# A change to a kernel

A Trainium2 kernel in Tile. Each change is traced through the code before it is run; then its result is given, and at the end why.

## The inputs

From the reference program:

~~~python
kernel_name = 'mk_adj_preln_d4_adj_64_1405c8'
~~~

The reference program's inputs, by name, type and shape:

~~~text
x: float32 [8, 2048, 64]
adj: float32 [2048, 2048]
L0_gnn_embedding: float32 [2048, 16]
L0_gnn_weight: float32 [16, 3, 64, 64]
L0_gnn_bias: float32 [16, 64]
L1_gnn_intervention_value: float32 [1, 64]
L1_gnn_W1: float32 [64, 128]
L1_gnn_b1: float32 [64]
L1_gnn_W2: float32 [64, 64]
L1_gnn_b2: float32 [64]
L2_gnn_w_nl: float32 [64, 2]
L2_gnn_b_nl: float32 [64]
L2_gnn_w_out: float32 [64, 64]
L2_gnn_b_out: float32 [64]
L3_gnn_a: float32 [128, 1]
~~~

## The kernel

This version passes the check below. Parts that the changes do not touch are left out, as marked.

~~~python
from contextlib import ExitStack, nullcontext
import concourse.bass as bass
import concourse.tile as tile
from concourse import mybir
from concourse.masks import make_identity
from concourse._compat import with_exitstack
F32 = mybir.dt.float32
F32R = mybir.dt.float32r
BF16 = mybir.dt.bfloat16
I32 = mybir.dt.int32
U8 = mybir.dt.uint8
AF = mybir.ActivationFunctionType
ALU = mybir.AluOpType
AX = mybir.AxisListType
EPS = 1e-5
ALPHA = 0.2
THRESHOLD = 0.5
INV_SQRT2 = 2.0 ** -0.5
KR, QE, CAP = 80.0, 50.0, 26.0
def kernel_body(tc: tile.TileContext, *args):
    nc = tc.nc
    with tc.tile_pool(name="flagp", bufs=1) as flagp:
        flag = flagp.tile([1, 1], I32, name="flag")
        uniform_path(tc, flag, *args)
        other = nc.values_load(flag[0:1, 0:1], min_val=0, max_val=1)
        with tc.If(other > 0):
            general_path(tc, *args)
@with_exitstack
def uniform_path(
# ... lines 30 to 36 left out
    bias: bass.AP,
    iv: bass.AP,
    w1: bass.AP,
    b1: bass.AP,
# ... lines 41 to 48 left out
):
    nc = tc.nc
    P = 128
    B, N, C = x.shape
    NP = B // 2
    NCH = N // P
    NB = N // 512
    D, K = weight.shape[0], weight.shape[1]
    DG = 512 // C
    G2 = 2 * NCH
    dram = ctx.enter_context(tc.tile_pool(name="dram", bufs=1, space=bass.MemoryType.DRAM))
    pro, prx = ExitStack(), ExitStack()
    psums = [pro.enter_context(tc.tile_pool(name="psump", bufs=1, space=bass.MemoryType.PSUM))]
    consts = ctx.enter_context(tc.tile_pool(name="consts", bufs=1))
    adjp = ctx.enter_context(tc.tile_pool(name="adjp", bufs=1))
    small = ctx.enter_context(tc.tile_pool(name="small", bufs=2))
    work = ctx.enter_context(tc.tile_pool(name="work", bufs=2))
    BT = adjp.tile([P, NCH, N], F32R, name="BT")
    xs = [dram.tile([P, NCH, 2 * C], F32, name=f"xs{p}") for p in range(NP)]
    hs = [dram.tile([P, NCH, 2 * C], F32, name=f"hs{p}") for p in range(NP)]
    crowD = dram.tile([1, N], F32, name="crowD")
    biasD = dram.tile([P, NCH, C], F32, name="biasD")
    t1D = dram.tile([P, N], F32, name="t1D")
    MD = dram.tile([N, N], BF16, name="MD")
    def bank(tag, name):
        return psums[-1].tile([P, 512], F32, tag=tag, name=name)
    def keep_warm(tag, times):
        warm = bank(tag, "warm")
        for _ in range(times):
            nc.tensor.matmul(warm[:, :P], ones, ones, start=True, stop=True)
    def block(tag, name, bufs):
        return work.tile([P, 4, 2 * C], F32, tag=tag, name=name, bufs=bufs)
    ident = consts.tile([P, P], F32, name="ident")
    nc.gpsimd.memset(ident, 0.0)
    order = [nc.gpsimd.affine_select(
        out=ident, in_=ident, compare_op=ALU.not_equal, fill=1.0, base=0,
        pattern=[[-1, P]], channel_multiplier=1,
    )]
    ones = consts.tile([P, P], F32, name="ones")
    nc.vector.memset(ones, 1.0)
    mhalf = consts.tile([P, 8], F32, name="mhalf")
    nc.gpsimd.memset(mhalf, -0.5)
    def part(nb):
        return slice(4 * nb, 4 * nb + 4)
    def rows_of(a, m):
        return a.rearrange("(b p t) n -> b t p n", p=P, t=4)[m // 4, m % 4]
    def runs_of(a, p, nb):
        return a[2 * p:2 * p + 2].rearrange("e (b p t) c -> b p e (t c)", p=P, t=4)[nb]
    def runs(acc):
        return acc.rearrange("p j f -> p (j f)").rearrange("p (e r) -> p e r", e=2)
    def nodes(acc):
        return acc.rearrange("p j f -> p (j f)").rearrange("p (e j c) -> p j e c", e=2, c=C)
    def load_x(layer, p, nb, queue=nc.sync):
        acc = block("acc", f"acc_{layer}_{p}_{nb}", 2)
        fill_x(acc, layer, p, nb, queue)
        return acc
    def fill_x(acc, layer, p, nb, queue=nc.sync):
        if layer == 0:
            return queue.dma_start(runs(acc), runs_of(x, p, nb))
        return queue.dma_start(acc, xs[p][:, part(nb), :])
    def load_h(p, nb, name, pool):
        t = pool.tile([P, 4, 2 * C], F32, tag="hb", name=f"hb_{name}", bufs=2 if lastp else 3)
        (nc.sync if lastp else nc.scalar).dma_start(t, hs[p][:, part(nb), :])
        return t
    def load_crow(nb, name, tag="crow"):
        t = work.tile([P, 512], F32, tag=tag, name=f"crow_{name}", bufs=2)
        nc.sync.dma_start(t, crowD[:, nb * 512:(nb + 1) * 512].to_broadcast([P, 512]))
        return t
    def groups(t):
        return t.rearrange("p j (b c) -> p (j b) c", b=2)
    def split(t):
        return t.rearrange("p j (b c) -> p j b c", b=2)
    def each(t):
        return t.rearrange("p (j b) -> p j b", b=2)
# ... lines 123 to 126 left out
    def norm_stages(xt, name, done, out_):
        z = block("z", f"z_{name}", 3)
        g = groups(z)
        mean = small.tile([P, 8], F32, name="mean")
        nc.vector.tensor_reduce(each(mean), nodes(xt), axis=AX.X, op=ALU.add)
        for e in range(2):
            firsts.append(nc.vector.scalar_tensor_tensor(
                split(z)[:, :, e], each(mean)[:, :, e, None].to_broadcast([P, 4, C]), -1.0 / C,
                nodes(xt)[:, :, e], op0=ALU.mult, op1=ALU.add
            ))
        sq = block("sq", f"sq_{name}", 1)
        squares.append(nc.scalar.activation(sq, z, AF.Square))
        yield
        var = small.tile([P, 8], F32, name="var", bufs=3)
        nc.vector.tensor_reduce(var, groups(sq), axis=AX.X, op=ALU.add)
        variances.append(
            nc.vector.tensor_scalar(var, var, 1.0 / C, EPS, op0=ALU.mult, op1=ALU.add)
        )
        rstd = small.tile([P, 8], F32, name="rstd", bufs=3)
        powers.append(nc.gpsimd.tensor_tensor(rstd, var, mhalf, op=ALU.pow))
        yield
        h = z if out_ is None else out_
        scales.append(nc.vector.scalar_tensor_tensor(
            groups(h), g, 0.0, rstd[:, :, None].to_broadcast([P, 8, C]), op0=ALU.max, op1=ALU.mult
        ))
        done(h)
        yield
    def norm_relu(xt, name, done, out_=None):
        n = norm_stages(xt, name, done, out_)
        next(n)
        pending.append([n, 2])
    def go_on():
        with tc.issue_after(ahead.pop().ins) if ahead else nullcontext():
            for e in list(pending):
                next(e[0])
                e[1] -= 1
                if e[1] == 0:
                    pending.remove(e)
        ahead.clear()
        if later:
            later.pop(0)()
    def all_done():
        while pending:
            go_on()
    copies = []
    lastp = []
    def halves(src, name, pool=None, later=None):
        pool, bufs = (work, 6) if pool is None else (pool, 4)
        Hq = pool.tile([P, 4, 2 * C], F32R, tag="H", name=f"H_{name}", bufs=bufs)
        Lq = pool.tile([P, 4, 2 * C], F32R, tag="L", name=f"L_{name}", bufs=bufs)
        Hv, Lv = (split(a) if len(src.shape) == 4 else a for a in (Hq, Lq))
        copies.append(nc.scalar.copy(Hv, src))
        def rest():
            lows.append(nc.vector.tensor_tensor(Lv, src, Hv.bitcast(F32), op=ALU.subtract))
        rest() if later is None else later.append(rest)
        return Hq, Lq
    def scaled(ps, out, crow):
        crow, to = (a.rearrange("p (t q) -> p t q", t=4) for a in (crow, out))
        ahead.append(nc.vector.tensor_tensor(
            to, ps.rearrange("p (q t) -> p t q", t=4), crow, op=ALU.mult
        ))
        products.append(ahead[-1])
        return out
    def product(hl, nb, name, out, crow, fill={}, tag="mm"):
        ps = bank(tag, f"bv_{name}")
        chunks(ps, hl, nb, range(NCH), fill)
        return scaled(ps, out, crow)
    def chunks(ps, hl, nb, ms, fill={}):
        for m in ms:
            for i in range(2):
                nc.tensor.matmul(
                    ps, hl[m // 4][i][:, m % 4, :], BT[:, m, nb * 512:(nb + 1) * 512],
                    start=(m == 0 and i == 0), stop=(m == NCH - 1 and i == 1),
                )
            if m in fill:
                fill[m]()
    def transposed(src, name):
        pt = psums[-1].tile([P, 4, P], F32, tag="tr", name=f"pt_{name}")
        for t in range(4):
            nc.tensor.transpose(pt[:, t, :], src(t), ident)
        return pt
    def to_feat(h, out, name):
        pt = transposed(lambda t: h[:, t, :], name)
        nc.scalar.copy(out, pt.rearrange("p t n -> p (t n)"))
        return out
    l0 = ExitStack()
    l0t = ctx.enter_context(tc.tile_pool(name="l0t", bufs=1))
    l0f = []
    def term(k, name):
        pool = l0t if k == 1 else l0f[0]
        return pool.tile([P, 512], F32, tag=f"t{k}", name=name, bufs=(2, 4, 1)[k])
    def norm_0(p, nb, also=None, xt=None):
        def done(z):
            if also is not None:
                also(z)
            stored.append(
                (nc.gpsimd if xt is None else nc.scalar).dma_start(hs[p][:, part(nb), :], z)
            )
        if xt is not None:
            return norm_stages(xt, f"0_{p}_{nb}", done, None)
        norm_relu(load_x(0, p, nb), f"0_{p}_{nb}", done)
    l0p = l0.enter_context(tc.tile_pool(name="l0p", bufs=1))
    wt = l0p.tile([P, K, D * C], F32, name="wt")
    prox = prx.enter_context(tc.tile_pool(name="prox", bufs=1))
    emb = consts.tile([P, NCH, D], F32, name="emb")
    norm_order = tuple((p, nb) for nb in range(NB) for p in range(2))
    x01, loads = [], []
    def load_x01(queue):
        p, nb = norm_order[len(x01)]
        nm = f"x_{p}_{nb}"
        if p == 1:
            t = term(1, nm).rearrange("p (j f) -> p j f", j=4)
        else:
            t = block("acc" if nb < 2 else "crow", nm, 2)
        loads.append(fill_x(t, 0, p, nb, queue))
        x01.append(t)
    def spare(tag, name):
        return work.tile([P, 512], F32, tag=tag, name=name, bufs=6)
    BTf = BT.bitcast(F32)
    cols = consts.tile([P, NCH, 1], F32, name="cols")
    def load_dg(q):
        loads.append(nc.gpsimd.dma_start(dg[q], bass.AP(
            tensor=adj.tensor, offset=adj.offset + 4 * q * (P * N + P),
            ap=[[N, P], [P * N + P, 4], [1, P]],
        )))
    def make_cols(q):
        for t in range(4):
            nc.vector.scalar_tensor_tensor(
                dg[q][:, t, :], dg[q][:, t, :], 1.0, ident,
                op0=ALU.mult, op1=ALU.mult, accum_out=cols[:, 4 * q + t, :],
            )
    def load_adj(m):
        loads.append(nc.gpsimd.dma_start(BT[:, m, :], rows_of(adj, m)))
    def load_wt(k):
        loads.append(nc.gpsimd.dma_start(
            wt[:C, k, :].rearrange("i (d o) -> i d o", d=D),
            weight[:, k].rearrange("d i o -> i d o"),
        ))
    def pool_loads(behind, what):
        order.append(behind)
        for f, i in what:
            with tc.issue_after(order[-1].ins):
                f(i)
            order.append(loads[-1])
    def behind_a(f, made):
        with tc.issue_after(chain_a[-1].ins) if chain_a else nullcontext():
            f()
        chain_a.append(made[-1])
    def sign(m):
        def half(hf):
            part_ = slice(hf * (N // 2), (hf + 1) * (N // 2))
            signs.append(nc.scalar.activation(BT[:, m, part_], BTf[:, m, part_], AF.Sign))
        for hf in range(2):
            behind_a(lambda: half(hf), signs)
    crows = []
    def make_crow(nb):
        pg = transposed(lambda t: cols[:, 4 * nb + t, :].to_broadcast([P, P]), f"c_{nb}")
        tag = "crow" if nb < 2 else "acc"
        crow = work.tile([P, 512], F32, tag=tag, name=f"crow_{nb}", bufs=2)
        nc.vector.tensor_copy(
            crow.rearrange("p (t q) -> p t q", t=4),
            pg.rearrange("p t n -> p (t n)").rearrange("p (q t) -> p t q", t=4),
        )
        nc.gpsimd.dma_start(crowD[:, nb * 512:(nb + 1) * 512], crow[0:1, :])
        crows.append(crow)
# ... lines 292 to 294 left out
    mask = prox.tile([P, 8, 1], F32, name="mask")
    bias8 = prox.tile([P, 1, C], F32, name="bias8")
    def load_emb(_):
        loads.append(nc.gpsimd.dma_start(
            emb.rearrange("p (b t) d -> p b (t d)", t=4),
            embedding.rearrange("(b p t) d -> p b (t d)", p=P, t=4),
        ))
    def load_bias(_):
        loads.append(nc.gpsimd.dma_start(bias8, bass.AP(
            tensor=bias.tensor, offset=bias.offset, ap=[[0, P // D], [C, D], [1, C]]
        )))
    def make_mask():
        nc.gpsimd.memset(mask, 1.0)
        for base, step, sign_ in ((0, -D, 1), (D - 1, D, -1)):
            last = nc.gpsimd.affine_select(
                out=mask[:, :, 0], in_=mask[:, :, 0], compare_op=ALU.is_ge, fill=0.0,
                base=base, pattern=[[step, 8]], channel_multiplier=sign_,
            )
        return last
    def turn_emb(last):
        pe = bank("tr", "pe")
        with tc.issue_after(last.ins):
            for g in range(2):
                nc.tensor.transpose(
                    pe[:, g * P:(g + 1) * P],
                    emb[:, 8 * g:8 * g + 8, :].rearrange("p j d -> p (j d)"), ident,
                )
        chain_v.append(nc.vector.tensor_copy(eT[:, :2 * P], pe[:, :2 * P]))
    def bias_products(last):
        for g in range(2):
            pb = bank("tr", f"pb_{g}")
            with tc.issue_after(last.ins):
                nc.tensor.matmul(pb, eT[:, g * P:(g + 1) * P], bd, start=True, stop=True)
            chain_v.append(nc.vector.tensor_copy(bnb[g], pb))
            nc.gpsimd.dma_start(
                biasD[:, 8 * g:8 * g + 8, :], bnb[g].rearrange("p (j c) -> p j c", c=C)
            )
    def back(src, p, nb):
        pt = transposed(lambda t: src[:, t * P:(t + 1) * P], f"t1_{p}_{nb}")
        return halves(pt, f"t1_{p}_{nb}")
    def term1(p, hl, behind):
        t1T, hl1 = [], []
        def go_back(nb):
            hl1.append(back(t1T[nb], p, nb))
        for nb in range(NB):
# ... lines 340 to 353 left out
    def behind_v(f):
        with tc.issue_after(chain_v[-1].ins) if chain_v else nullcontext():
            f()
    def low():
        behind_v(rests.pop(0))
        chain_v.append(lows[-1])
    norms = []
    def stage(k, i):
        p, nb = norm_order[k]
# ... lines 363 to 375 left out
    def norm_block(k):
        stage(k, 0)
        sign(2 * k - 2)
        sign(2 * k - 1)
        low()
        stage(k, 1)
        stage(k, 2)
    def step(p, m, banks):
        for i in range(2):
            for nb, ps in enumerate(banks):
                last = nc.tensor.matmul(
                    ps, hls[p][m // 4][i][:, m % 4, :], BT[:, m, nb * 512:(nb + 1) * 512],
                    start=(m == 0 and i == 0), stop=(m == NCH - 1 and i == 1),
                )
        return last
    banks = [[bank(f"b{4 * p + nb}", f"bv_{p}_{nb}a") for nb in range(4 - p)] for p in range(2)]
    keep_warm("tr", 34)
    for _ in range(2):
# ... lines 394 to 440 left out
            def columns():
                for q in range(NB):
                    make_cols(q)
# ... lines 444 to 455 left out
        wt_load = nc.sync.dma_start(wt[C:, k, :], wt[:C, k, :])
    t1T, hl1 = [], []
    for nb in range(NB):
        t1T.append(scaled(banks[0][nb], term(1, f"t1T_0_0_{nb}"), crows[nb]))
    def to_t1D(ps, nb):
        tx = work.tile([P, 512], F32, tag="z", name=f"t1T_0_1_{nb}a", bufs=3)
        scaled(ps, tx, crows[nb])
        nc.gpsimd.dma_start(t1D[:, nb * 512:(nb + 1) * 512], tx)
    def go_back(nb):
        hl1.append(back(t1T[nb], 0, nb))
    go_back(0)
    for nb in range(3):
        to_t1D(banks[1][nb], nb)
    h_first = spare("H", "h_first").rearrange("p (j f) -> p j f", j=4)
    nc.sync.dma_start(h_first, hs[0][:, part(0), :])
    nm = "0_1_3a"
    tx = work.tile([P, 512], F32, tag="z", name=f"t1T_{nm}", bufs=3)
# ... lines 473 to 488 left out
    l0f.append(l0.enter_context(tc.tile_pool(name="l0f", bufs=1)))
    l0q = l0.enter_context(tc.tile_pool(name="l0q", bufs=1))
    wD = dram.tile([P, 8, P], F32, name="wD")
    def fill_row(t, src):
        nc.sync.dma_start(
            t.rearrange("p (b c) -> p b c", b=2),
            bass.AP(tensor=src.tensor, offset=src.offset, ap=[[0, P], [0, 2], [1, C]]),
        )
    def col(src, width, name, t=None):
        t = consts.tile([P, width], F32, name=name) if t is None else t
        for hf in range(2):
            with tc.issue_after(wt_load.ins):
                nc.sync.dma_start(t[hf * C:(hf + 1) * C, :], src)
        return t
    b2r = l0q.tile([P, C], F32, name="b2r")
    with tc.issue_after(wt_load.ins):
        nc.sync.dma_start(b2r, b2[None, :].to_broadcast([P, C]))
    b1c = consts.tile([P, 1], F32, name="b1c")
    b1s = consts.tile([P, 1], F32, name="b1s")
    def make_weights():
        col(b1[:, None], 1, "b1c", b1c)
        b2c = col(b2[:, None], 1, "b2c")
        bnl = col(b_nl[:, None], 1, "bnl")
        wn = col(w_nl, 2, "wnl")
        ws = consts.tile([P, 1], F32, name="wsum")
        raw = block("z", "wz0", 3)
        nc.gpsimd.memset(raw, 0.0)
        for i, w in enumerate((w1[:, :C], w1[:, C:], w2, w_out)):
            for hf in range(2):
                hs_ = slice(hf * C, (hf + 1) * C)
                nc.sync.dma_start(raw[hs_, i, hs_], w)
        yield
        tr, pr = (block("z", f"wz{i}", 3) for i in (1, 2))
        nc.vector.tensor_copy(tr, transposed(lambda t: raw[:, t, :], "wT"))
        nc.vector.tensor_copy(w1e, tr[:, 1])
        ps = psums[-1].tile([P, 4, P], F32, tag="tr", name="wP")
        b2b, bnb = b2c.to_broadcast([P, P]), bnl.to_broadcast([P, P])
        pairs = ((raw[:, 2], tr[:, 0]), (raw[:, 2], tr[:, 1]), (b2b, tr[:, 1]), (bnb, tr[:, 3]))
        for i, (lhsT, rhs) in enumerate(pairs):
            nc.tensor.matmul(ps[:, i, :], lhsT, rhs, start=True, stop=True)
        nc.vector.tensor_copy(pr, ps)
        p1 = bank("tr", "wb1s")
        nc.tensor.matmul(p1[:, :1], tr[:, 0], b2c, start=True, stop=True)
        nc.vector.tensor_tensor(b1s, p1[:, :1], b1c, op=ALU.add)
        fill_row(raw[:, 0, :], b_out)
        nc.vector.tensor_tensor(pr[:, 3, :], pr[:, 3, :], raw[:, 0, :], op=ALU.add)
        with tc.issue_after(chain[-1].ins):
            nc.vector.tensor_scalar(wn, wn, INV_SQRT2, None, op0=ALU.mult)
            nc.vector.tensor_tensor(ws, wn[:, 0:1], wn[:, 1:2], op=ALU.add)
        nc.vector.tensor_scalar(tr[:, 3, :], tr[:, 3, :], ws, None, op0=ALU.mult)
        for hf in range(2):
            with tc.issue_after(wt_load.ins):
                nc.sync.dma_start(ivt[:, hf * C:(hf + 1) * C], iv)
        nc.gpsimd.dma_start(wD[:, 0:4], tr)
        nc.gpsimd.dma_start(wD[:, 4:8], pr)
        yield
    w1e = consts.tile([P, P], F32, name="w1e")
    ivt = consts.tile([1, P], F32, name="ivt")
    def feat(i, name):
        if i == 0:
            return term(1, name)
        return lastp[0].tile([P, 512], F32, tag="fm", name=name, bufs=4)
    two = (slice(0, C), slice(C, P))
    def back_two(fTs, wmat, name):
        ps = psums[-1].tile([P, 2, 512], F32, tag="big", name=f"bn_{name}")
        for i, fT in enumerate(fTs):
            for t in range(4):
                for hf in range(2):
                    for bb in range(2):
                        at = t * P + hf * C
                        nc.tensor.matmul(
                            ps[two[hf], bb, (4 * i + t) * C:(4 * i + t + 1) * C],
                            fT[two[bb], at:at + C], wmat[two[bb], two[bb]],
                            start=True, stop=True,
                        )
        return ps.rearrange("p b (t c) -> p t b c", c=C)
    def back_whole(fT, wmat, name):
        ps = bank("mm", f"bn_{name}").rearrange("p (t f) -> p t f", t=4)
        for t in range(4):
            nc.tensor.matmul(ps[:, t, :], fT[:, t * P:(t + 1) * P], wmat, start=True, stop=True)
        return ps
    items = [(1, p) for p in range(NP)] + [(2, p) for p in range(NP)]
    ops = {}
    relus = []
    def begin_next(n, q):
        if n >= len(items):
            return
        layer, p = items[n]
        nm = f"{layer}_{p}_{q}"
        hl, gT = ops.setdefault(n, ([], []))
        h = load_h(p, q, nm, lastp[0] if n else l0q)
        if layer == 2:
            hl.append(halves(h, nm))
            return
        if q == 0:
            with tc.issue_after(relus[-1].ins) if relus else nullcontext():
                nc.scalar.copy(h[0:1, 0, :], ivt)
        gT.append(to_feat(h, feat(0, f"gT_{nm}"), nm))
    def first_operand(q):
        begin_next(0, q)
        hl, gT = ops[0]
        hl.append(halves(back_whole(gT[q], w1e, f"u_{q}"), f"u_{q}"))
    def halve_two(n, q):
        if n < NP:
            hl, gT = ops[n]
            ps = back_two(gT[q:q + 2], w1e, f"u_{n}_{q}")
            for i in range(2):
                hl.append(halves(ps[:, 4 * i:4 * i + 4], f"u_{n}_{q + i}"))
    def rows4(r, times=4):
        return r.rearrange("p (b c) -> p b c", b=2)[:, None].to_broadcast([P, times, 2, C])
    def keep(p, nb, acc, name, more):
        norm_relu(acc, name, lambda z: nc.gpsimd.dma_start(hs[p][:, part(nb), :], z))
        nc.gpsimd.tensor_tensor(nodes(acc), nodes(acc), more, op=ALU.add)
        kept.append(nc.gpsimd.dma_start(xs[p][:, part(nb), :], acc))
    chain, kept = [], []
    def node_weights(p, nb, terms, between):
        acc = load_x(0, p, nb)
        bn = l0q.tile([P, 4, C], F32, name="bn", bufs=2)
        nc.sync.dma_start(bn, biasD[:, part(nb), :])
        odd = l0q.tile([P, 4, 2 * C], F32, name="odd")
        av, ov = nodes(acc), nodes(odd)
        for t in range(4):
            ts = slice(t * P, (t + 1) * P)
            for dg in range(D // DG):
                y = psums[-1].tile([P, 2, 512], F32, tag="big", name=f"y_{p}_{nb}_{t}_{dg}")
                for k in range(K):
                    for bb in range(2):
                        hs_ = slice(bb * C, (bb + 1) * C)
                        nc.tensor.matmul(
                            y[:, bb, :], terms[k][hs_, ts], wt[hs_, k, dg * 512:(dg + 1) * 512],
                            start=(k == 0), stop=(k == K - 1),
                        )
                for d in range(DG):
                    e = dg * DG + d
                    yd, ec = y[:, :, d * C:(d + 1) * C], emb[:, 4 * nb + t, e:e + 1]
                    xj = (av, ov)[d % 2][:, t]
                    old = xj if e != 1 else bn[:, t, None, :].to_broadcast([P, 2, C])
                    last = nc.vector.scalar_tensor_tensor(
                        xj, yd, ec, old, op0=ALU.mult, op1=ALU.add
                    )
            ahead.append(last)
            chain.append(last)
            go_on()
            between(nb, t)
        nc.vector.tensor_tensor(acc, acc, odd, op=ALU.add)
        keep(p, nb, acc, f"1_{p}_{nb}", b2r[:, None, None].to_broadcast([P, 4, 2, C]))
    def feat_0(p, q):
        h = h_first if p + q == 0 else load_h(p, q, f"f0_{p}_{q}", l0q)
        return to_feat(h, term(0, f"t0T_{p}_{q}"), f"0_{p}_{q}")
    first_t0 = []
    for p in range(NP):
        hl_next, t1T_next = [], []
        loaded = {}
        def load_next(q):
            nm = f"0_{p + 1}_{q}"
            if p == 0:
                loaded[q] = l0q.tile([P, 512], F32, tag="hb", name=f"t1b_{nm}", bufs=3)
                nc.scalar.dma_start(loaded[q], t1D[:, q * 512:(q + 1) * 512])
            elif p + 1 < NP:
                loaded[q] = load_h(p + 1, q, nm, l0q)
        def halve_next(q):
            if q in loaded:
                src = loaded.pop(q)
                with tc.issue_after(chain[-1].ins):
                    hl_next.append(
                        back(src, 1, q) if p == 0 else halves(src, f"0_{p + 1}_{q}")
                    )
        def between(nb, t):
            if 4 * p + nb + 1 == 4 * NP:
                first_operand(t)
            elif nb == 2 and t == 1:
                halve_next(0)
            elif nb == 3:
                halve_next(t + 1)
                if t == 0:
                    load_next(3)
        def reload_t1(q):
            t = term(1, f"t1T_0_1_{q}")
            nc.sync.dma_start(t, t1D[:, q * 512:(q + 1) * 512])
            t1T_next.append(t)
        if p > 1:
            steps = make_weights()
            def behind(nb):
                if p + 1 < NP:
                    norm_0(p + 1, nb)
                elif nb in (0, 2):
                    next(steps)
            t1T, hl1 = term1(p, hl, behind)
        for nb in range(NB):
            nm = f"0_{p}_{nb}b"
            crow = load_crow(nb, nm)
            t2T = product(
                hl1, nb, nm, term(2, f"t2T_{nm}"), crow,
                fill={12: lambda: first_t0.append(feat_0(0, 0))} if p + nb == 0 else {},
                tag="mm" if p + nb else "b6",
            )
            if p + nb == 0:
                t0T = first_t0[0]
            go_on()
            t0T_next = feat_0(*divmod(4 * p + nb + 1, 4)) if 4 * p + nb + 1 < 4 * NP else None
            if p + nb == 0:
                pro.close()
                psums.append(ctx.enter_context(
                    tc.tile_pool(name="psum", bufs=2, space=bass.MemoryType.PSUM)
                ))
            if nb == 3:
                load_next(2)
            node_weights(p, nb, (t0T, t1T[nb], t2T), between)
            t0T = t0T_next
            if nb in (1, 2):
                load_next(nb - 1)
            with tc.issue_after(kept[-1].ins):
                m = 4 * p + nb
                nc.gpsimd.dma_start(rows_of(MD, m), BTf[:, m, :])
# ... lines 703 to 707 left out
        else:
            hl = hl_next
    l0.close()
    lastw = ctx.enter_context(tc.tile_pool(name="lastw", bufs=1))
    wl = lastw.tile([P, 8, P], F32, name="wl")
    nc.sync.dma_start(wl, wD)
    w1vT, w1eT, w2T, wos, w1v2, w1e2, r1e, rbo = (wl[:, i, :] for i in range(8))
    lastp.append(ctx.enter_context(tc.tile_pool(name="lastp", bufs=1)))
    bad = lastp[0].tile([P, NCH, NB], F32, name="bad")
    tested = []
    def test_load():
        if len(tested) == NCH * NB:
            return
        i, q = divmod(len(tested), NB)
        rows, part_ = slice(i * P, (i + 1) * P), slice(q * 512, (q + 1) * 512)
        st = lastp[0].tile([P, 512], F32, name="st", bufs=3)
        nc.sync.dma_start(st, adj[rows, part_])
        mt = lastp[0].tile([P, 512], BF16, name="mt", bufs=3)
        nc.sync.dma_start(mt, MD[part_, rows], transpose=True)
        tested.append((st, mt))
    def test(k):
        i, q = divmod(k, NB)
        st, mt = tested[k]
        junk = lastp[0].tile([P, 512], U8, name="junk")
        nc.vector.scalar_tensor_tensor(
            junk, mt, cols[:, i, :], st, op0=ALU.mult, op1=ALU.not_equal,
            accum_out=bad[:, i, q:q + 1],
        )
        test_load()
    def test_end():
        for op, lim in ((ALU.is_gt, THRESHOLD), (ALU.is_lt, 0.0)):
            w = lastp[0].tile([P, NCH, 1], F32, name="w", bufs=2)
            nc.vector.tensor_scalar(w, cols, lim, None, op0=op)
            nc.vector.tensor_tensor(bad[:, :, 0:1], bad[:, :, 0:1], w, op=ALU.add)
        tot = lastp[0].tile([P, 1], F32, name="tot")
        nc.vector.tensor_reduce(tot, bad.rearrange("p i q -> p (i q)"), axis=AX.X, op=ALU.add)
        pf = bank("tr", "pf")
        nc.tensor.matmul(pf[:1, :1], tot, ones[:, :1], start=True, stop=True)
        nc.vector.tensor_scalar(flag, pf[:1, :1], 0.0, None, op0=ALU.is_gt)
    carry = []
    def step1(n, p, st, hl, gT):
        last = st == 2
        nm = f"1_{p}_{st}"
        g_new, hl_new, crow_of = [], [], {}
        def map_two(nb):
            ph = [bank("tr", f"ph_{nm}_{nb}_{bb}") for bb in range(2)]
            w = w1v2 if st else w1vT
            for i in range(2):
                for bb in range(2):
                    nc.tensor.matmul(
                        ph[bb][two[bb ^ i], :], w[two[bb], two[bb]], gT[nb + i][two[bb], :],
                        start=True, stop=True,
                    )
            for i in range(2):
                for bb in range(2):
                    nc.scalar.copy(gT[nb + i][two[bb], :], ph[bb][two[bb ^ i], :])
# ... lines 764 to 778 left out
        def sums_of(nb):
            crow_of[nb] = load_crow(nb, f"{nm}_{nb}")
            return bank("mm", f"bv_{nm}_{nb}")
        def scale(ps, nb):
            g_new.append(scaled(ps, feat((st + 1) % 2, f"g_{nm}_{nb}"), crow_of[nb]))
        def add(nb):
            g = g_new[nb]
            gadd = nc.vector.tensor_tensor(g, g, gT[nb], op=ALU.add)
            relus.append(nc.scalar.activation(g, g, AF.Relu, bias=b1s if st else b1c))
            if not last:
                k = 2 * (8 * p + 4 * st + nb)
                with tc.issue_after(gadd.ins):
                    test(k)
                    test(k + 1)
# ... lines 793 to 818 left out
        fill = {}
# ... lines 820 to 831 left out
    def layer1(n, p):
        hl, gT = ops[n]
        for st in range(3):
            hl, gT = step1(n, p, st, hl, gT)
        if n == NP - 1:
            begin_next(n + 1, 3)
    accs, es, zs, pS, totals = [], [], {}, {}, []
    sel = lastp[0].tile([P, P], F32, name="sel")
# ... lines 840 to 856 left out
    def sums(g):
        p, nb = divmod(g, NB)
# ... lines 859 to 867 left out
        if nb == NB - 1 or g + 2 == NP * NB:
            if not final:
                four = lastp[0].tile([P, 2 * C], F32, name="four")
                nc.vector.tensor_copy(four, pS[p][:, :2 * C])
                def total():
                    pS[p] = bank("tr", f"pS4_{p}")
                    nc.tensor.matmul(
                        pS[p][:, :2 * C], sel, four, start=True, stop=(nb == NB - 1)
                    )
                    if nb == NB - 1:
                        later.append(lambda: outputs(p))
# ... lines 879 to 888 left out
    def outputs(p):
        for nb in range(NB):
            acc = accs[NB * p + nb]
            for e in range(2):
                half = nodes(acc)[:, :, e]
                nc.vector.scalar_tensor_tensor(
                    half, pS[p][:, None, e * C:(e + 1) * C].to_broadcast([P, 4, C]), 1.0 / N, half,
                    op0=ALU.mult, op1=ALU.add
                )
            queue = nc.scalar if nb % 2 == 0 and p == NP - 1 else nc.sync
            queue.dma_start(runs_of(out, p, nb), runs(acc))
    def layer2(n, p):
        hl, _ = ops[n]
        def behind_all(q):
            with tc.issue_after(products[-1].ins), tc.issue_after(squares[-1].ins):
                begin_next(n + 1, q)
        def maps(g):
            if g == 0:
                return carry.pop()()
            for k in (g - 4, g - 3):
                if k >= 0:
                    sums(k)
            finish2(g - 2, 2)
        single = NP * NB - 4
        for nb in range(NB):
# ... lines 914 to 931 left out
            e = lastp[0].tile([P, 512], F32, tag="st", name=f"e_{nm}", bufs=3)
# ... lines 933 to 940 left out
    for _ in range(3):
        test_load()
    for n, (layer, p) in enumerate(items):
# ... lines 944 to 966 left out
):
    nc = tc.nc
    P = 128
    B, N, C = x.shape
    NP = B // 2
    NCH = N // P
    NB = N // 512
    D, K = weight.shape[0], weight.shape[1]
    DG = 512 // C
    G2 = 2 * NCH
    consts = ctx.enter_context(tc.tile_pool(name="g_consts", bufs=1))
    adjp = ctx.enter_context(tc.tile_pool(name="g_adjp", bufs=1))
    work = ctx.enter_context(tc.tile_pool(name="g_work", bufs=2))
    small = ctx.enter_context(tc.tile_pool(name="g_small", bufs=2))
    dram = ctx.enter_context(tc.tile_pool(name="g_dram", bufs=1, space=bass.MemoryType.DRAM))
    psum = ctx.enter_context(tc.tile_pool(name="g_psum", bufs=2, space=bass.MemoryType.PSUM))
    adjT = adjp.tile([P, NB, NCH, 512], F32, name="adjT")
    xs = [dram.tile([P, NCH, 2 * C], F32, name=f"g_xs{p}") for p in range(NP)]
    def node_tile(name):
        return work.tile([P, NCH, 2 * C], F32, tag="nm", name=name)
    def feat_tile(name):
        return work.tile([P, N], F32, tag="fm", name=name)
    def blk(tag, name, parts=P):
        return work.tile([parts, 512], F32, tag=tag, name=name)
    def bank(tag, name):
        return psum.tile([P, 512], F32, tag=tag, name=name)
    ident = consts.tile([P, P], F32, name="ident")
    make_identity(nc, ident)
    mhalf = consts.tile([P, G2], F32, name="mhalf")
    nc.vector.memset(mhalf, -0.5)
    qe_col = consts.tile([P, 1], F32, name="qe_col")
    nc.vector.memset(qe_col, QE)
    def load_x(layer, p):
        xt = work.tile([P, NCH, 2 * C], F32, tag="x", name=f"x_{layer}_{p}")
        if layer == 0:
            for bb in range(2):
                nc.sync.dma_start(
                    xt[:, :, bb * C:(bb + 1) * C], x[2 * p + bb].rearrange("(j p) c -> p j c", p=P)
                )
        else:
            nc.sync.dma_start(xt, xs[p])
        return xt
    def store_x(layer, p, xt):
        if layer < 3:
            nc.gpsimd.dma_start(xs[p], xt)
        else:
            for bb in range(2):
                nc.gpsimd.dma_start(
                    out[2 * p + bb].rearrange("(j p) c -> p j c", p=P), xt[:, :, bb * C:(bb + 1) * C]
                )
    def groups(t):
        return t.rearrange("p j (b c) -> p (j b) c", b=2)
    def spread(t, n):
        return t[:, :, None].to_broadcast([P, t.shape[1], n])
    def norm_relu(xt, name, pad=0):
        if pad:
            h = work.tile([P, NCH, 2, C + pad], F32, tag="nm", name=f"h_{name}")
            hg = h.rearrange("p j b c -> p (j b) c")[:, :, :C]
        else:
            h = node_tile(f"h_{name}")
            hg = groups(h)
        mean = small.tile([P, G2], F32, name="mean")
        nc.vector.tensor_reduce(mean, groups(xt), axis=AX.X, op=ALU.add)
        nc.vector.tensor_scalar(mean, mean, 1.0 / C, None, op0=ALU.mult)
        nc.vector.tensor_tensor(hg, groups(xt), spread(mean, C), op=ALU.subtract)
        var = small.tile([P, G2], F32, name="var")
        for q in range(4):
            sq = blk("blkb", f"sq_{name}_{q}")
            nc.scalar.activation(sq.rearrange("p (g c) -> p g c", c=C), hg[:, 8 * q:8 * q + 8, :], AF.Square)
            nc.vector.tensor_reduce(
                var[:, 8 * q:8 * q + 8], sq.rearrange("p (g c) -> p g c", c=C), axis=AX.X, op=ALU.add
            )
        nc.vector.tensor_scalar(var, var, 1.0 / C, EPS, op0=ALU.mult, op1=ALU.add)
        rstd = small.tile([P, G2], F32, name="rstd")
        nc.gpsimd.tensor_tensor(rstd, var, mhalf, op=ALU.pow)
        nc.vector.scalar_tensor_tensor(
            hg, hg, 0.0, spread(rstd, C), op0=ALU.max, op1=ALU.mult
        )
        return h
    def adj_mm(v, nb, name):
        ps = bank("mm", f"av_{name}_{nb}")
        for m in range(NCH):
            nc.tensor.matmul(ps, v[:, m, :], adjT[:, nb, m, :], start=(m == 0), stop=(m == NCH - 1))
        return ps
    def to_feat(v, name):
        vT = feat_tile(f"T_{name}")
        for nb in range(NB):
            ps = bank("tr", f"tf_{name}_{nb}")
            for t in range(4):
                nc.tensor.transpose(ps[:, t * P:(t + 1) * P], v[:, 4 * nb + t, :], ident)
            nc.scalar.copy(vT[:, nb * 512:(nb + 1) * 512], ps)
        return vT
    x_next = load_x(0, 0)
    l0 = ExitStack()
    l0p = l0.enter_context(tc.tile_pool(name="g_l0p", bufs=1))
    emb = l0p.tile([P, NCH, D], F32, name="emb")
    nc.sync.dma_start(emb, embedding.rearrange("(j p) d -> p j d", p=P))
    bias_t = l0p.tile([D, C], F32, name="bias_t")
# ... lines 1065 to 1081 left out
    wt = l0p.tile([P, K, D * C], F32, name="wt")
    for k in range(K):
        for hf in range(2):
# ... lines 1085 to 1090 left out
    bias_n = l0p.tile([P, NCH, C], F32, name="bias_n")
# ... lines 1092 to 1105 left out
    def two_halves(src, width, name, pool=None):
        t = (pool or consts).tile([P, width], F32, name=name)
        for hf in range(2):
            nc.sync.dma_start(t[hf * C:(hf + 1) * C, :], src)
        return t
    def row(src, reps, name, pool=None):
        t = (pool or consts).tile([P, reps, C], F32, name=name)
        nc.sync.dma_start(t, bass.AP(tensor=src.tensor, offset=src.offset, ap=[[0, P], [0, reps], [1, C]]))
        return t
    def block_diag_T(src, name, pool=None):
        st = blk("blka", f"st_{name}", C)
        for hf in range(2):
            nc.sync.dma_start(st[:, hf * C:(hf + 1) * C], src)
        ps = bank("tr", f"ps_{name}")
        nc.tensor.transpose(ps[:, :C], st[:, :P], ident[:C, :C])
        t = (pool or consts).tile([P, P], F32, name=name)
        nc.vector.memset(t, 0.0)
        for hf in range(2):
            s = slice(hf * C, (hf + 1) * C)
            nc.vector.tensor_copy(t[s, s], ps[s, :C])
        return t
    later = {}
    def load_later():
# ... lines 1129 to 1134 left out
        for hf in range(2):
            nc.sync.dma_start(w2n[hf * C:(hf + 1) * C, hf * C:(hf + 1) * C], w2)
        for name in ("w1v", "w1e"):
            ps = bank("tr", f"ps_{name}2")
            nc.tensor.matmul(ps[:, :P], w2n, later[name], start=True, stop=True)
            t = consts.tile([P, P], F32, name=f"{name}2")
# ... lines 1141 to 1146 left out
        later["r1e"] = consts.tile([P, P], F32, name="r1e")
# ... lines 1148 to 1151 left out
        later["b1s"] = consts.tile([P, 1], F32, name="b1s")
        nc.vector.tensor_tensor(later["b1s"], ps[:, :1], later["b1"], op=ALU.add)
        later["b2r"] = row(b2, 2, "b2r")
        ivt = consts.tile([1, 2 * C], F32, name="ivt")
        for hf in range(2):
            nc.sync.dma_start(ivt[:, hf * C:(hf + 1) * C], iv)
        later["iv"] = ivt
    def load_last(pool):
        later["wo"] = block_diag_T(w_out, "wod", pool)
        later["bnl"] = two_halves(b_nl[:, None], 1, "bnl", pool)
        later["bor"] = row(b_out, 2, "bor", pool)
        later["a1"] = row(a[:C, 0], 1, "a1r", pool)
        later["a2"] = row(a[C:, 0], 1, "a2r", pool)
        wn = two_halves(w_nl, 2, "wnl", pool)
        ws = pool.tile([P, 1], F32, name="wsum")
        nc.vector.tensor_scalar(wn, wn, INV_SQRT2, None, op0=ALU.mult)
        nc.vector.tensor_tensor(ws, wn[:, 0:1], wn[:, 1:2], op=ALU.add)
        later["wsum"] = ws
    def layer0(p, xt, h, hook):
        nm = f"0_{p}"
        t1T = feat_tile(f"t1T_{p}")
        t1 = node_tile(f"t1_{p}")
        for nb in range(NB):
# ... lines 1175 to 1186 left out
        t0T = to_feat(h, nm)
# ... lines 1188 to 1193 left out
        for nb in range(NB):
# ... lines 1195 to 1199 left out
            for t in range(4):
# ... lines 1201 to 1203 left out
                for dg in range(D // DG):
                    y = psum.tile([P, 2, 512], F32, tag="big", name=f"y_{p}_{j}_{dg}")
# ... lines 1206 to 1219 left out
    def back_to_nodes(fT, wmat, name):
        ps = psum.tile([P, 4, 2 * C], F32, tag="big", name=f"bn_{name}")
        for t in range(4):
            nc.tensor.matmul(ps[:, t, :], fT[:, t * P:(t + 1) * P], wmat, start=True, stop=True)
        return ps
    def add_row(xt, r):
        f = r.rearrange("p b c -> p (b c)")
        nc.vector.tensor_tensor(
            xt, xt, f[:, None, :].to_broadcast([P, NCH, 2 * C]), op=ALU.add
        )
# ... lines 1230 to 1232 left out
        gT = to_feat(v, f"1_{p}")
        u = node_tile(f"u_{p}")
        for nb in range(NB):
# ... lines 1236 to 1268 left out
    def layer2(p, xt, h, hook):
        add_row(xt, later["bor"])
        for nb in range(NB):
            ps = adj_mm(h, nb, f"2_{p}")
            if nb == 1:
                hook()
            gT = blk("blka", f"gT_{p}_{nb}")
            nc.scalar.activation(gT, ps, AF.Identity, bias=later["bnl"], scale=later["wsum"])
            pn = back_to_nodes(gT, later["wo"], f"2_{p}_{nb}")
            js = slice(4 * nb, 4 * nb + 4)
            nc.vector.tensor_tensor(xt[:, js, :], pn, xt[:, js, :], op=ALU.add)
    def make_mask():
        for nb in range(NB):
            for q in range(4):
                m = adjT[:, nb, 4 * q:4 * q + 4, :]
                nc.vector.tensor_scalar(m, m, THRESHOLD, None, op0=ALU.is_gt)
    def scores(p, h, l3p, ones):
        hg = h.rearrange("p j b c -> p (j b) c")[:, :, :C]
        s1 = l3p.tile([P, NCH, 2], F32, name="s1", bufs=1)
        s2 = l3p.tile([P, NCH, 2], F32, name="s2", bufs=1)
# ... lines 1289 to 1297 left out
        mx = l3p.tile([P, 2], F32, name="mx", bufs=1)
# ... lines 1299 to 1301 left out
        mx2 = l3p.tile([2, 1], F32, name="mx2", bufs=1)
# ... lines 1303 to 1305 left out
        S = l3p.tile([P, 2], F32, name="S", bufs=1)
# ... lines 1307 to 1310 left out
        G = l3p.tile([P, NCH, 2], F32, name="G")
        R = l3p.tile([P, NCH, 2], F32, name="R")
        E = l3p.tile([P, NCH, 2], F32, name="E")
# ... lines 1314 to 1321 left out
        hsum = l3p.tile([P, 2 * C], F32, name="hsum")
        nc.vector.tensor_copy(hsum, pS[:, :2 * C])
        Ef = E.rearrange("p j b -> p (j b)")
        nc.vector.tensor_tensor(hg, hg, spread(Ef, C), op=ALU.mult)
        nc.scalar.copy(h.rearrange("p j b c -> p (j b) c")[:, :, C:], Ef[:, :, None])
        return G, R, hsum
    def attention(p, xt, h, l3p, G, R, hsum, hook):
        nc.gpsimd.tensor_scalar(xt, xt, -1.0, None, op0=ALU.add)
        for bb in range(2):
            bs = slice(bb * C, (bb + 1) * C)
            for n2 in range(NB // 2):
                Grow = l3p.tile([P, 2, 512], F32, name="Grow")
# ... lines 1334 to 1341 left out
                acc = psum.tile([P, 2, 512], F32, tag="big", name=f"acc_{p}_{bb}_{n2}")
# ... lines 1343 to 1362 left out
    def finish_into(l3p):
        def finish(xt, acc, hsum, bs, nb, nm):
            oT = blk("blka", f"oT_{nm}", C + 1)
            nc.scalar.copy(oT, acc)
            po = psum.tile([P, 4, P], F32, tag="mm", name=f"po_{nm}")
# ... lines 1368 to 1371 left out
            o = l3p.tile([P, 4, C + 1], F32, name="o")
            nc.scalar.copy(o, po[:, :, :C + 1])
            none = l3p.tile([P, 4, 1], F32, name="none")
            rden = l3p.tile([P, 4, 1], F32, name="rden")
# ... lines 1376 to 1397 left out
    for n in range(4 * NP):
        layer, p = n // NP, n % NP
        if layer == 1 and p == 0:
            l0.close()
            load_last(ctx.enter_context(tc.tile_pool(name="g_lastp", bufs=1)))
        if layer == 3 and p == 0:
            l3p = l3.enter_context(tc.tile_pool(name="g_l3p", bufs=2))
            ones = l3p.tile([P, P], F32, name="ones", bufs=1)
# ... lines 1406 to 1409 left out
        xt, h, sc = nxt["x"], nxt["h"], nxt.get("sc")
        if n + 1 < 4 * NP:
            nxt["x"] = load_x((n + 1) // NP, (n + 1) % NP)
        def hook():
            m = n + 1
            if m < 4 * NP:
                h_m = norm_relu(nxt["x"], f"{m // NP}_{m % NP}", pad=1 if m // NP == 3 else 0)
                nxt["h"] = h_m
                nxt["sc"] = scores(m % NP, h_m, l3p, ones) if m // NP == 3 and m % NP else None
# ... lines 1419 to 1428 left out
_INS = [
# ... lines 1430 to 1433 left out
_OUTS = [((8, 2048, 64), "float32")]
def kernel(**inputs):
# ... lines 1436 to 1442 left out
    for name in _INS:
        a = _np.ascontiguousarray(inputs[name])
        arrays[f"in_{name}_dram"] = a
        args.append(nc.dram_tensor(f"in_{name}_dram", a.shape, _mybir.dt.from_np(a.dtype), kind="ExternalInput").ap())
    for i, (shape, dtype) in enumerate(_OUTS):
        dt = _mybir.dt.from_np(_np.dtype(dtype))
        args.append(nc.dram_tensor(f"out_{i}_dram", shape, dt, kind="ExternalOutput").ap())
# ... lines 1450 to 1455 left out
~~~

## The check

Each version is built for the chip and then run in the instruction-level simulator with its race detector on. The run must end, and the outputs must be finite and agree with the reference within bounds. A version can fail by a data race, a semaphore race, a deadlock, NaN or inf, wrong values, a read of memory that it has not written, or a refusal by the build. The simulator fills memory that was never written with NaN and refuses most reads of bytes that still belong to an earlier tile. Tile gives a tile its slot at its first write; tiles of one tag take their slots in the order in which the code first writes them, while other ready work may be reordered; a deadlock over slots is found when the kernel is built. The race detector takes semaphore waits and drains, with what follows from them, as order. Queue order serves between TensorE's matmuls and transposes, except in the row-tile case below; on another engine it does not order a compute instruction's write after an earlier compute instruction's read, whatever the distance. It also counts as data races, when nothing orders them, two engines on one PSUM bank and 32-partition quadrant, reads included; two matmuls from different row tiles of one tiling mode into one bank and quadrant; and two Pool instructions in which different Q7 cores both read or both write the same 16 partitions, the cores being counted from each operand's start partition. A wait on an engine's compute instruction covers its earlier compute instructions. Most reads of SBUF or PSUM bytes last written under another tensor's name are refused, padding included.

## Change 1, to the kernel above

~~~diff
--- before.py
+++ after.py
@@ -9,6 +9,7 @@
 BF16 = mybir.dt.bfloat16
 I32 = mybir.dt.int32
 U8 = mybir.dt.uint8
+U16 = mybir.dt.uint16
 AF = mybir.ActivationFunctionType
 ALU = mybir.AluOpType
 AX = mybir.AxisListType
@@ -70,6 +71,9 @@
     biasD = dram.tile([P, NCH, C], F32, name="biasD")
     t1D = dram.tile([P, N], F32, name="t1D")
     MD = dram.tile([N, N], BF16, name="MD")
+    hp = [[
+        dram.tile([NB, 2, P, 512], U16, name=f"hp{layer}_{p}") for p in range(NP)
+    ] for layer in range(2)]
     def bank(tag, name):
         return psums[-1].tile([P, 512], F32, tag=tag, name=name)
     def keep_warm(tag, times):
@@ -110,6 +114,30 @@
         t = pool.tile([P, 4, 2 * C], F32, tag="hb", name=f"hb_{name}", bufs=2 if lastp else 3)
         (nc.sync if lastp else nc.scalar).dma_start(t, hs[p][:, part(nb), :])
         return t
+    def bits(t):
+        return t.bitcast(U16)
+    def store_planes(h, layer, p, nb):
+        pl = bits(block("z", f"pl_{layer}_{p}_{nb}", 3).rearrange("p t f -> p (t f)"))
+        hv = bits(h.rearrange("p t f -> p (t f)")).rearrange("p (q s) -> p s q", s=2)
+        pl = pl.rearrange("p (s q) -> p s q", s=2)
+        for s in range(2):
+            nc.scalar.copy(pl[:, s], hv[:, s])
+        nc.gpsimd.dma_start(hp[layer][p][nb].rearrange("s p q -> p s q"), pl)
+    def load_planes(layer, p, nb, pool):
+        t = pool.tile([P, 512], F32, tag="hb", name=f"pt_{layer}_{p}_{nb}", bufs=2 if lastp else 3)
+        pt = bits(t).rearrange("f (s n) -> f s n", s=2)
+        for s in range(2):
+            nc.sync.dma_start(
+                pt[:, s].bitcast(BF16),
+                hp[layer][p][nb, s].rearrange("p (t f) -> (p t) f", t=4).bitcast(BF16),
+                transpose=True,
+            )
+        return pt
+    def join_planes(pt, out):
+        ov = bits(out).rearrange("f (t n s) -> f s t n", t=4, s=2)
+        for s in range(2):
+            nc.scalar.copy(ov[:, s], pt[:, s].rearrange("f (n t) -> f t n", t=4))
+        return out
     def load_crow(nb, name, tag="crow"):
         t = work.tile([P, 512], F32, tag=tag, name=f"crow_{name}", bufs=2)
         nc.sync.dma_start(t, crowD[:, nb * 512:(nb + 1) * 512].to_broadcast([P, 512]))
@@ -222,6 +250,8 @@
             stored.append(
                 (nc.gpsimd if xt is None else nc.scalar).dma_start(hs[p][:, part(nb), :], z)
             )
+            if xt is None:
+                store_planes(z, 0, p, nb)
         if xt is not None:
             return norm_stages(xt, f"0_{p}_{nb}", done, None)
         norm_relu(load_x(0, p, nb), f"0_{p}_{nb}", done)
@@ -536,14 +566,12 @@
             nc.vector.tensor_scalar(wn, wn, INV_SQRT2, None, op0=ALU.mult)
             nc.vector.tensor_tensor(ws, wn[:, 0:1], wn[:, 1:2], op=ALU.add)
         nc.vector.tensor_scalar(tr[:, 3, :], tr[:, 3, :], ws, None, op0=ALU.mult)
-        for hf in range(2):
-            with tc.issue_after(wt_load.ins):
-                nc.sync.dma_start(ivt[:, hf * C:(hf + 1) * C], iv)
+        col(iv.rearrange("o c -> c o"), 1, "ivt", ivt)
         nc.gpsimd.dma_start(wD[:, 0:4], tr)
         nc.gpsimd.dma_start(wD[:, 4:8], pr)
         yield
     w1e = consts.tile([P, P], F32, name="w1e")
-    ivt = consts.tile([1, P], F32, name="ivt")
+    ivt = consts.tile([P, 1], F32, name="ivt")
     def feat(i, name):
         if i == 0:
             return term(1, name)
@@ -576,14 +604,14 @@
         layer, p = items[n]
         nm = f"{layer}_{p}_{q}"
         hl, gT = ops.setdefault(n, ([], []))
-        h = load_h(p, q, nm, lastp[0] if n else l0q)
         if layer == 2:
-            hl.append(halves(h, nm))
+            hl.append(halves(load_h(p, q, nm, lastp[0]), nm))
             return
+        pt = load_planes(1, p, q, lastp[0] if n else l0q)
+        with tc.issue_after(relus[-1].ins) if relus else nullcontext():
+            gT.append(join_planes(pt, feat(0, f"gT_{nm}")))
         if q == 0:
-            with tc.issue_after(relus[-1].ins) if relus else nullcontext():
-                nc.scalar.copy(h[0:1, 0, :], ivt)
-        gT.append(to_feat(h, feat(0, f"gT_{nm}"), nm))
+            nc.scalar.copy(gT[0][:, 0:1], ivt)
     def first_operand(q):
         begin_next(0, q)
         hl, gT = ops[0]
@@ -596,8 +624,10 @@
                 hl.append(halves(ps[:, 4 * i:4 * i + 4], f"u_{n}_{q + i}"))
     def rows4(r, times=4):
         return r.rearrange("p (b c) -> p b c", b=2)[:, None].to_broadcast([P, times, 2, C])
-    def keep(p, nb, acc, name, more):
-        norm_relu(acc, name, lambda z: nc.gpsimd.dma_start(hs[p][:, part(nb), :], z))
+    def store_h(z, p, nb):
+        nc.gpsimd.dma_start(hs[p][:, part(nb), :], z)
+    def keep(p, nb, acc, name, more, store=store_h):
+        norm_relu(acc, name, lambda z: store(z, p, nb))
         nc.gpsimd.tensor_tensor(nodes(acc), nodes(acc), more, op=ALU.add)
         kept.append(nc.gpsimd.dma_start(xs[p][:, part(nb), :], acc))
     chain, kept = [], []
@@ -631,11 +661,17 @@
             go_on()
             between(nb, t)
         nc.vector.tensor_tensor(acc, acc, odd, op=ALU.add)
-        keep(p, nb, acc, f"1_{p}_{nb}", b2r[:, None, None].to_broadcast([P, 4, 2, C]))
-    def feat_0(p, q):
-        h = h_first if p + q == 0 else load_h(p, q, f"f0_{p}_{q}", l0q)
-        return to_feat(h, term(0, f"t0T_{p}_{q}"), f"0_{p}_{q}")
-    first_t0 = []
+        keep(p, nb, acc, f"1_{p}_{nb}", b2r[:, None, None].to_broadcast([P, 4, 2, C]),
+             lambda z, p, nb: store_planes(z, 1, p, nb))
+    first_t0, restaged = [], []
+    def restage(times):
+        for _ in range(times):
+            p, q = divmod(len(restaged) + 1, NB)
+            if p > 1:
+                return
+            h = block("z", f"h_{p}_{q}", 3)
+            restaged.append(nc.sync.dma_start(h, hs[p][:, part(q), :]))
+            store_planes(h, 0, p, q)
     for p in range(NP):
         hl_next, t1T_next = [], []
         loaded = {}
@@ -654,6 +690,8 @@
                         back(src, 1, q) if p == 0 else halves(src, f"0_{p + 1}_{q}")
                     )
         def between(nb, t):
+            if t == 2 and ahead_t0:
+                join_planes(*ahead_t0)
             if 4 * p + nb + 1 == 4 * NP:
                 first_operand(t)
             elif nb == 2 and t == 1:
@@ -679,22 +717,29 @@
             crow = load_crow(nb, nm)
             t2T = product(
                 hl1, nb, nm, term(2, f"t2T_{nm}"), crow,
-                fill={12: lambda: first_t0.append(feat_0(0, 0))} if p + nb == 0 else {},
+                fill={12: lambda: first_t0.append(
+                    to_feat(h_first, term(0, "t0T_0_0"), "0_0_0")
+                )} if p + nb == 0 else {},
                 tag="mm" if p + nb else "b6",
             )
             if p + nb == 0:
                 t0T = first_t0[0]
             go_on()
-            t0T_next = feat_0(*divmod(4 * p + nb + 1, 4)) if 4 * p + nb + 1 < 4 * NP else None
+            ahead_t0 = []
             if p + nb == 0:
                 pro.close()
                 psums.append(ctx.enter_context(
                     tc.tile_pool(name="psum", bufs=2, space=bass.MemoryType.PSUM)
                 ))
+            if p == 0:
+                restage(2)
             if nb == 3:
                 load_next(2)
+            if 4 * p + nb + 1 < 4 * NP:
+                at = divmod(4 * p + nb + 1, NB)
+                ahead_t0 = [load_planes(0, *at, l0q), term(0, "t0T_%d_%d" % at)]
             node_weights(p, nb, (t0T, t1T[nb], t2T), between)
-            t0T = t0T_next
+            t0T = ahead_t0[-1] if ahead_t0 else None
             if nb in (1, 2):
                 load_next(nb - 1)
             with tc.issue_after(kept[-1].ins):
~~~

### Trace

1. The diff in order, no judgement.
   - `U16` is added; `hp[layer][p]` is DRAM `[4, 2, 128, 512]` U16, with NB = 4 and NP = 4.
   - `store_planes` takes one tile of tag "z" (work, bufs=3), makes two ScalarE copies and one Pool DMA.
   - `load_planes` takes one tile of tag "hb" and issues two transposing DMAs from nc.sync. `join_planes` makes two ScalarE copies.
   - `norm_0` calls `store_planes` when `xt is None`.
   - `ivt` becomes `[P, 1]`, filled through `col`.
   - `begin_next` reads planes for layer 1, then writes column 0 of `gT[0]`.
   - `keep` takes a `store` argument; `node_weights` passes layer-1 planes in place of the `hs` store.
   - `restage(2)` runs for p == 0 after `pro.close()`: an "h" tile and a "pl" tile, both tag "z".
   - `between` joins at t == 2; `ahead_t0` replaces `t0T_next`.

2. Are the layouts right? `hv` views 1024 halfwords as q = 512, s = 2, and plane s holds half s of word q = t·128 + f. The source `"p (t f) -> (p t) f"` is `[512, 128]`, so the transposed column is 4p + t. `"f (n t) -> f t n"` picks column 4n + t and writes word t·128 + n of `out`. `to_feat` put node (n, t) at t·128 + n too. For word 0, node 0, both agree, and `gT[0][:, 0:1]` is that same node that `h[0:1, 0, :]` was. The layout holds.

3. Are the copies exact and legal? A uint16 up to 65535 passes through ScalarE's fp32 without loss. Both sides are SBUF at 2-byte alignment. The transposes have 2-byte elements, 512 source rows (a multiple of 16) and an SBUF destination starting at byte 0 or 1024 of the tile. Low halves viewed as BF16 may carry NaN bit patterns, but the DMA has BF16 on both sides and does no cast; the Trainium skill does not say how such patterns are treated on the way. This stays a small residue.

4. Can two transpose streams meet? The new ones and the `MD` transposes all come from nc.sync, one stream as the Trainium skill's DMA page defines it.

5. Is `ivt` filled for both halves? `col` writes `t[hf * C:(hf + 1) * C, :]` for hf 0 and 1, source `[64, 1]` from `iv`. `first_operand` runs at p == 3, nb == 3, after `next(steps)` at nb == 2. Written before read.

6. Are the planes of pairs 0 and 1 written before they are read? `divmod(len(restaged) + 1, 4)` gives (0,1), (0,2) at nb 0; (0,3), (1,0) at nb 1; (1,1), (1,2) at nb 2; (1,3) at nb 3, then `p > 1` returns. `load_planes` reads (0,1), (0,2), (0,3), (1,0) in pair 0. Each comes later than its store. Block (0,0) comes from `h_first`.

7. Does "hb" (3 slots in l0q) run out? At nb 3 the live tiles are load_next(1), load_next(2) and the planes of (p+1, 0). At t == 0 `halve_next(1)` comes before `load_next(3)`, so a slot comes free. At t == 2 the join frees the planes. No cycle.

8. Does "z" (3 slots in work) run out? A norm's z lives from `next(n)` in `norm_relu` through two further stages; `pending.append([n, 2])` runs them in two `go_on` calls. `done(h)` now needs a second "z" tile, `pl`, before z's last reader exists. One `keep` alone: at pair 0, nb 1, live are z_keep (after the first `go_on`), then h and pl of (0,3): three tiles. The next h waits for h of (0,3), which is free after its copies; the next pl waits for the first pl's DMA. Then `go_on` at t == 0 takes `pl_1_0_0`. With a single pending norm it fits exactly.

9. Is a second norm pending in pair 0? Blocks `hs[2]` need a writer. The printed `norm_0` call in `behind` uses p + 1 with p > 1, so only pair 3. The printed `norm_order` covers pairs 0 and 1. The writer of `hs[2]` stands in left-out lines, so it is bounded from the printed reads.
   In pair 1, `load_next(2)` at nb == 3 reads `hs[2][:, part(2), :]` before `node_weights`. A norm begun at the end of pair 1, nb 2 gets its first further stage at the `go_on` after `product` and its store only at t == 0, behind that read. A one-per-block schedule in pair 1 would therefore read unwritten DRAM in the passing code. The norms of pair 2 come earlier: in the tail of pair 0's loop (where `reload_t1(q)`, whose call is also unseen, belongs), or in the prologue.

10. Pair 0 with such a norm, by hand. End of nb 0: `keep` begins z_A (slot 0), `norm_0(2, 0)` begins z_B (slot 1). nb 1: `go_on` after `product` runs the variance stage of both; both remain live, since their scale and `done` are still to come. `restage(2)` then takes h of (0,3) in slot 2 and asks for `pl_0_0_3`. All slots are held.
    - h is read by the copies that write this same pl, so it cannot be released.
    - z_A is released only after the copies into `pl_1_0_0`, and z_B only after those into `pl_0_2_0`.
    - Both of those are tag "z" tiles first written later in the code, so they queue behind `pl_0_0_3`.
    This is a closed cycle: pl waits for a slot, and each slot waits for a later pl.

11. Could reordering break it? Scales for z_A may run early, but z_A's `store_planes` cannot, as tiles of one tag are first written in code order. Before the change, `done` issued only a DMA out of z, so two live norms needed two slots and no third. The added tiles consume the margin.

12. What of nb 0 itself? `go_on` comes before `restage`, with no `keep` pending yet; earlier "z" users such as the `t1T_0_1` tiles drain through DMAs. No trouble there. For pair 3, `raw`, `tr`, `pr` take three slots, but z of `keep(2, 3)` should be done by nb 2; the calls in `term1` are left out.

13. Weighing. Layout, write order, "hb" slots and transpose streams hold. The thinnest place is tag "z": two pending norms plus h and pl need four slots of three. The unseen place of `norm_0(2, nb)` is the only soft link, though the reads of `hs[2]` in pair 1 push it into pair 0 or before. Forecast: the build finds a deadlock over the slots of "z", at pair 0, nb 1.

Verdict before the run: it deadlocks (chance of passing: 27 in 100).

### Result

The version deadlocked.

~~~text
DeadlockException: Deadlock detected!
Tile pl_0_0_3_1047 (needed by I-1048, InstTensorCopy from kernel.py::124) is waiting for a slot of tag 'z' of pool 'work' (bufs=3); all of that tag's slots are held by h_0_3_1045, z_0_2_0_991, z_1_0_0_977.
Tile acc_0_0_2_1286 (needed by I-1287, InstDMACopy from kernel.py::111) is waiting for a slot of tag 'acc' of pool 'work' (bufs=2); all of that tag's slots are held by acc_0_0_1_1061, acc_0_2_1_1214.
Tile bn_1758 (needed by I-1759, InstDMACopy from kernel.py::637) is waiting for a slot of tag 'bn' (without tag= or offset=, a tile's tag is its name) of pool 'l0q' (bufs=2); all of that tag's slots are held by bn_1288, bn_1518.
Tile t1T_0_1_2_1446 (needed by I-1447, InstDMACopy from kernel.py::705) is waiting for a slot of tag 't1' of pool 'l0t' (bufs=4); all of that tag's slots are held by t1T_0_0_2_682, t1T_0_0_3_684, t1T_0_1_0_987, t1T_0_1_1_1212.
Tile crow_0_1_1b_1905 (needed by I-1906, InstDMACopy from kernel.py::143) is waiting for a slot of tag 'crow' of pool 'work' (bufs=2); all of that tag's slots are held by crow_0_0_3b_1457, crow_0_1_0b_1705.
Tile y_0_2_1_0_1332 (needed by I-1333, InstMatmult from kernel.py::647) is waiting for a slot of tag 'big' of pool 'psum' (bufs=2); all of that tag's slots are held by y_0_2_0_0_1291, y_0_2_0_1_1306.
Tile t2T_0_0_3b_1459 (needed by I-1493, InstTensorTensor from kernel.py::213) is waiting for a slot of tag 't2' of pool 'l0f' (bufs=1); all of that tag's slots are held by t2T_0_0_2b_1225.
Tile bv_0_1_1b_1908 (needed by I-1909, InstMatmult from kernel.py::225) is waiting for a slot of tag 'mm' of pool 'psum' (bufs=2); all of that tag's slots are held by bv_0_0_3b_1460, bv_0_1_0b_1708.
If the tiles on a line above must be live at the same time, raise bufs= for their tag or give some of them another tag.
  line 1495, in kernel: with _tile.TileContext(nc) as tc:
~~~

## Trying a fix

Step 10 found this. `pl_0_0_3` is its fourth tile, `h_0_3`, `z_0_2_0` and `z_1_0_0` the three holders, `bufs=3`; `z_0_2_0` confirms where `norm_0(2, 0)` runs. The planes can take a slot outside "z"; "sq" already has one, whose reader in pair 0's loop needs no later "sq" or "z" tile.

~~~diff
--- before.py
+++ after.py
@@ -118,5 +118,5 @@
         return t.bitcast(U16)
     def store_planes(h, layer, p, nb):
-        pl = bits(block("z", f"pl_{layer}_{p}_{nb}", 3).rearrange("p t f -> p (t f)"))
+        pl = bits(block("sq", f"pl_{layer}_{p}_{nb}", 1).rearrange("p t f -> p (t f)"))
         hv = bits(h.rearrange("p t f -> p (t f)")).rearrange("p (q s) -> p s q", s=2)
         pl = pl.rearrange("p (s q) -> p s q", s=2)
~~~

A "z" tile now leaves after its copies without another "z" slot. `pl` waits only for an earlier `pl` DMA or for a variance reduce, which needs nothing from a later tile, even where that reduce stands later in the same `go_on`. SBUF stays the same size, which matters because about 207 KiB is already counted. Remaining risks are left-out "sq" users, "hb" order, and NaN patterns in the low planes viewed as BF16, none of which has run yet. Chance of passing: 66 in 100.

The patched version produced NaN or inf.

~~~text
NonfiniteError: hp0_0_89 has 108 nan elements, 0.164794921875%
~~~

### A second try, on top of the first

The deadlock over "z" is gone, and a fault that it hid now shows, the residue that step 3 left. 108 of 65536 elements are 0.1648 percent, so the message counts one plane `hp[0][0][nb, s]`, 512 by 128. A low halfword is free mantissa bits; its bits 14 to 7 are all ones in about 1 of 256, and roughly half of the values are zeros from the relu, which gives about 0.2 percent. The cause is `.bitcast(BF16)` on source and destination in `load_planes`: integers are handed over as floats. High halves of finite values are never NaN. A repair must give the transposes the planes' own type, so that all 32 bits survive. Masking bits would lose precision. Both casts stand only here; `MD` is truly BF16.

~~~diff
--- before.py
+++ after.py
@@ -129,6 +129,6 @@
         for s in range(2):
             nc.sync.dma_start(
-                pt[:, s].bitcast(BF16),
-                hp[layer][p][nb, s].rearrange("p (t f) -> (p t) f", t=4).bitcast(BF16),
+                pt[:, s],
+                hp[layer][p][nb, s].rearrange("p (t f) -> (p t) f", t=4),
                 transpose=True,
             )
~~~

Both sides of each transpose are U16 as declared, elements stay two bytes, and shapes, order and slots do not move. An integer has no NaN pattern, and the joined words are the stored finite floats. The main risk is the type: the Trainium skill's DMA page lists bf16 and fp16 for the ucode-transpose path, so the build may refuse U16. Values and races past pair 0 are also untested, including the "hb" reuse. Chance of passing: 60 in 100.

The patched version passed the check.

The build ended and the check passed, so the patch cures the deadlock; it was not run on a chip. The second edit moves the same halfwords and changes only the type under which the transposes handle them; it was not run alone. No run shows that a chip would have altered the halfwords under BF16, so for the NaN fault the edit may only quiet the simulator's check. With the patch, planes and squares share one slot, so each waits for the last use of the one before it. "about 207 KiB is already counted" guesses at left-out lines. "A repair must give the transposes the planes' own type" is too strong: a lossless encoding without NaN patterns would also serve.

## Why change 1 failed

The rule that decides the case is Tile's: tiles of one tag are first written in code order, so a tile whose release needs a later tile of its own tag can wait forever once the slots are full. It is a stated rule of the check. Before the change, `done` wrote no tile of "z"; a norm tile left after its own scale and store.

The second fault has its own rule: the check refuses NaN in what a DMA reads from its source, as viewed under the type in which the DMA reads it. The message names `hp0_0`, the source of the transposes, which `load_planes` viewed as BF16. Arbitrary halfwords meet the rule as integers, not as BF16.

On a chip. The build stops while the instructions are being ordered, so no program exists and nothing reaches a chip.

The trace in hindsight. Step 10 decided the deadlock, in the right block. Step 9 inferred the place of `norm_0(2, nb)` around left-out lines, from the read of `hs[2]` in pair 1; the names `z_0_2_0` and `acc_0_2_1` confirm pair 0's loop. Step 12's remark on pair 3 rests partly on left-out calls in `term1`. Step 3 named the NaN patterns but weighed them as a small residue; they were the second fault, refused once the build ended. The patched version no longer uses the BF16 view, so its pass says nothing of how a chip moves such patterns.

To carry over. When a change makes a deferred stage, or a restaging helper, allocate a tile under the tag of the tile it reads, count every pending holder of that tag at that point, and check whether each holder's release needs a tile of the same tag that is first written later. When halfwords of a wider number are moved, give them a type in which every bit pattern they can hold is finite, such as an integer type.
